# A change to a kernel

A Trainium2 kernel in raw Bass. Each change is traced through the code before it is run; then its result is given, and at the end why.

## The inputs

From the reference program:

~~~python
kernel_name = 'mk_adaln_ffn_d1_seqx_r8_67c5cd'
~~~

The reference program's inputs, by name, type and shape:

~~~text
x: float32 [64, 32, 512]
cond_512: float32 [64, 64]
L0_cond_weights: float32 [4, 32, 32, 3]
L0_cond_biases: float32 [4, 32]
L0_cond_mod_w: float32 [4, 32, 64]
L0_cond_mod_b: float32 [4, 32]
L0_ffn_lora_A: float32 [8, 16, 512]
L0_ffn_lora_B: float32 [8, 512, 16]
L0_ffn_W: float32 [512, 512]
L0_ffn_bias: float32 [512]
L0_ffn_lora_weights: float32 [8]
~~~

## The kernel

This version passes the check below. Parts that the changes do not touch are left out, as marked.

~~~python
from contextlib import ExitStack
import numpy as np
import concourse.bass as bass
from concourse import mybir
F32 = mybir.dt.float32
F32R = mybir.dt.float32r
ALU = mybir.AluOpType
ACT = mybir.ActivationFunctionType
B, C, L = 64, 32, 512
LAYERS, K, STYLE = 4, 3, 64
RANKS = 128
P = 128
POS = P // C
J = L // POS
OCT = 8
QUAD = 4
NOCT = B // OCT
HALVES = OCT // QUAD
TAPS = 6
SCALE = 1.0 / float(np.sqrt(C * K ** 2))
LORA_SCALE = 32 / 16
EPS = 1e-8
SPLIT = [(1, 0), (0, 1), (0, 0)]
BLUR = [1 / 8, 3 / 8, 3 / 8, 1 / 8]
W0T, W2T, W1F, W0F, W1T, W2F, W3F = range(7)
def build(nc, wpack, style, cols, lora_a, lora_b, wt, bias, x_blocks, x_edges, x_rows, out):
    ctx = ExitStack()
    with ctx:
        def sb(name, shape, dtype=F32):
            return ctx.enter_context(nc.sbuf_tensor(name, shape, dtype))
        def pair(name, shape):
            return [sb(f"{name}_hi", shape, F32R), sb(f"{name}_lo", shape, F32R)]
        def pb(name, shape):
            return ctx.enter_context(nc.psum_tensor(name, shape, F32))
        def sem(name):
            return ctx.enter_context(nc.semaphore(name))
        w_sb = sb("w_sb", [P, 7, K * C])
# ... lines 38 to 43 left out
        x_edge = sb("x_edge", [P, 4, B])
        x_half = [sb(f"x_half{h}", [P, QUAD, J + 2]) for h in range(HALVES)]
        blur1 = sb("blur1", [P, TAPS * C])
        blur1r = sb("blur1r", [P, TAPS * C])
        blur3r = sb("blur3r", [P, TAPS * C])
        s0t = sb("s0t", [P, 8 * C])
        s2t = sb("s2t", [P, 6 * C])
        s1t = sb("s1t", [P, 10 * C])
        s0t_pair = pair("s0t_pair", [P, 8 * C])
        s2t_pair = pair("s2t_pair", [P, 6 * C])
# ... lines 54 to 56 left out
        s1f = sb("s1f", [P, 16 * C])
        s3f = sb("s3f", [P, 10 * C])
        w3_taps = sb("w3_taps", [P, 2, C])
        sty = sb("sty", [P, LAYERS, B])
        sty2 = sb("sty2", [P, LAYERS, B])
# ... lines 62 to 65 left out
        dem3 = sb("dem3", [P, B])
        eps_col = sb("eps_col", [P, 1])
        act_warm = sb("act_warm", [P, 1])
        wsq = sb("wsq", [C, LAYERS, K, C])
        wsum2 = sb("wsum2", [C, LAYERS, C])
        wsum2r = sb("wsum2r", [C, LAYERS, POS, C])
        sc_t = sb("sc_t", [P, B])
        sc_v = sb("sc_v", [P, B])
        sc_y0 = sb("sc_y0", [P, B])
# ... lines 75 to 102 left out
        w_part = sb("w_part", [P, 2, L])
        w_fold = sb("w_fold", [P, L])
        w_total = sb("w_total", [P, L])
        ones = sb("ones", [P, P])
        ps_y = [pb(f"ps_y{h}", [P, L]) for h in range(HALVES)]
        ps_z = [pb(f"ps_z{h}", [P, L]) for h in range(HALVES)]
        ps_av = pb("ps_av", [P, L])
        ps_ay0 = pb("ps_ay0", [P, L])
        ps_h = pb("ps_h", [P, L])
        ps_h4 = pb("ps_h4", [P, L])
        LORA_BANK = [ps_ay0, ps_h, ps_h4, ps_y[1]]
        e_dram = nc.dram_tensor("edge_rows", [2, 2 * POS, B, C], F32, kind="Internal").ap()
        ld_style = sem("ld_style")
        ld_cols = sem("ld_cols")
        ld_w = sem("ld_w")
# ... lines 118 to 122 left out
        ld_x = [sem(f"ld_x{h}") for h in range(HALVES)]
        ld_r = [sem(f"ld_r{h}") for h in range(HALVES)]
        zeroed = sem("zeroed")
        taps_zeroed = sem("taps_zeroed")
        ident_zero = sem("ident_zero")
        ident_ready = sem("ident_ready")
        strip_t = sem("strip_t")
        strip_s1t = sem("strip_s1t")
        split_high = sem("split_high")
        split_low = sem("split_low")
        strip_f = sem("strip_f")
        ve = sem("ve")
        coef_ready = sem("coef_ready")
        sty_ready = sem("sty_ready")
        demod_in = sem("demod_in")
        blur3_ready = sem("blur3_ready")
        blur1_ready = sem("blur1_ready")
        sty_mm = sem("sty_mm")
        dem_mm = sem("dem_mm")
        rooted = sem("rooted")
        lora_mm = sem("lora_mm")
        lora_added = sem("lora_added")
# ... lines 145 to 150 left out
        e_in = sem("e_in")
# ... lines 152 to 181 left out
        block = ctx.enter_context(nc.Block())
        def window(strip, first, n=POS):
            return strip[:, first * C:(first + n) * C]
        def over_c(t, n=C):
            return t.unsqueeze(2).broadcast_to([P, OCT, n])
        def every_other(t, q, k0):
            return t[q, :].rearrange("c (k o) -> c k o", o=C)[:, k0:min(k0 + 5, TAPS):2, :]
        @block.sync
        def _(sp):
            sp.dma_start(style_sb[:, :], style).then_inc(ld_style, 16)
            sp.dma_start(w_sb[:, :, :].rearrange("p k f -> p (k f)"), wpack).then_inc(ld_w, 16)
            sp.dma_start(x_edge[:, :, :], x_edges).then_inc(ld_xe, 16)
            sp.dma_start(w_eff[:, :, :].rearrange("p q o -> p (q o)"), wt).then_inc(ld_wt, 16)
            sp.wait_ge(zeroed, 1)
            for h in range(HALVES):
                sp.dma_start(x_half[h][:, :, 1:1 + J], x_blocks[:, h * QUAD:(h + 1) * QUAD, :]).then_inc(ld_x[h], 16)
            for h in range(HALVES):
                sp.dma_start(r_half[h][:, :], x_rows[h * P:(h + 1) * P, :]).then_inc(ld_r[h], 16)
            def shift_taps(n):
                sp.wait_ge(h_ready, n + 1)
                sp.dma_start(taps[C:P, :, 1, :, :], taps[0:P - C, :, 0, :, :]).then_inc(taps_in, 16)
                sp.dma_start(taps[0:3 * C, 1:3, 3, :, :], taps[C:P, 0:2, 0, :, :]).then_inc(taps_in, 16)
            shift_taps(0)
            sp.wait_ge(e_rows, 1)
            for side in range(2):
                sp.dma_start(e_dram[side].rearrange("k b c -> b k c"),
                             e_out[side * B:(side + 1) * B, :, :].bitcast(F32)
                             .rearrange("b a (q c) -> b (a q) c", q=POS)).then_inc(edge_written, 16)
            def octet(i, last):
                for h in range(HALVES):
                    sp.wait_ge(y_low[h], i + 1)
                    sp.dma_start(y_half[h][0:P:P - 1, :, :, :, :].bitcast(F32).rearrange("s a q b c -> s (a q) (b c)"),
                                 e_dram[:, :, bass.ds(i * OCT + h * QUAD, QUAD), :].rearrange("s k b c -> s k (b c)")
                                 ).then_inc(ends_in[h], 16)
                    if not last:
                        sp.wait_ge(conv_mm[h], i + 1)
                        sp.dma_start(x_half[h][:, :, 1:1 + J],
                                     x_blocks[:, bass.ds((i + 1) * OCT + h * QUAD, QUAD), :]).then_inc(ld_x[h], 16)
                if not last:
                    shift_taps(i + 1)
                for h in range(HALVES):
                    sp.wait_ge(o_ready[h], i + 1)
                    sp.dma_start(out[bass.ds((i * HALVES + h) * P, P), :], o_half[h][:, :]).then_inc(stored[h], 16)
                    if not last:
                        sp.dma_start(r_half[h][:, :],
                                     x_rows[bass.ds(((i + 1) * HALVES + h) * P, P), :]).then_inc(ld_r[h], 16)
            sp.wait_ge(edge_written, 32)
            with sp.Fori(0, NOCT - 1) as i:
                octet(i, False)
            octet(NOCT - 1, True)
            for h in range(HALVES):
                sp.wait_ge(stored[h], 16 * NOCT)
        @block.gpsimd
        def _(pool):
            nc.gpsimd.memset(eps_col[:, :], EPS)
            for t in (blur3r, blur1r, blur1, s2t, s0t, s0f, s1t, s2f, s3f, s1f):
                nc.gpsimd.memset(t[:, :], 0.0)
            for h in range(HALVES):
                nc.gpsimd.memset(x_half[h][:, :, 0:J + 2:J + 1], 0.0)
            nc.gpsimd.memset(ones[:, :], 1.0).then_inc(zeroed, 1)
            strips = (s2t, s2t_pair), (s0t, s0t_pair), (s1t, s1t_pair)
            def low_strip(k):
                full, (high, low) = strips[k]
                pool.wait_ge(split_high, k + 1)
                nc.gpsimd.tensor_tensor(low[:, :], full[:, :], high[:, :].bitcast(F32),
                                        ALU.subtract).then_inc(split_low, 1)
                pool.wait_ge(split_low, k + 1)
            pool.wait_ge(zeroed, 1)
            pool.wait_ge(ld_w, 16)
            for strip, kind in ((s2t, W2T), (s0t, W0T)):
                for p in range(POS):
                    q = slice(p * C, (p + 1) * C)
                    nc.gpsimd.tensor_copy(strip[q, p * C:(p + K) * C], w_sb[q, kind, :]).then_inc(strip_t, 1)
                if strip is s2t:
                    low_strip(0)
            pool.wait_ge(strip_t, 2 * POS)
            pool.wait_ge(ld_xe, 16)
            pool.wait_ge(sty_ready, 1)
            nc.gpsimd.tensor_tensor(e_x[:, :, :], x_edge[:, :, :], sty[:, 0:1, :].broadcast_to([P, 4, B]),
                                    ALU.mult).then_inc(e_in, 1)
            pool.wait_ge(e_in, 1)
            low_strip(1)
            nc.gpsimd.memset(taps[:, 2, 0, :, :], 0.0)
            nc.gpsimd.memset(taps[:, 0, :, :, :], 0.0).then_inc(taps_zeroed, 1)
            pool.wait_ge(taps_zeroed, 1)
            low_strip(2)
            nc.gpsimd.memset(ident[:, :], 0.0).then_inc(ident_zero, 1)
            pool.wait_ge(ident_zero, 1)
            nc.gpsimd.affine_select(out=ident[:, :], in_=ident[:, :], compare_op=ALU.not_equal, fill=1.0, base=0,
                                    pattern=[[-1, P]], channel_multiplier=1).then_inc(ident_ready, 1)
            pool.wait_ge(ident_ready, 1)
            for q in range(POS):
                pool.wait_ge(w_high, q + 1)
                nc.gpsimd.tensor_tensor(w_pair[1][:, q, :], w_eff[:, q, :], w_pair[0][:, q, :].bitcast(F32),
                                        ALU.subtract).then_inc(w_low, 1)
                pool.wait_ge(w_low, q + 1)
            pool.wait_ge(lora_added, POS)
            for k in range(2):
                nc.gpsimd.tensor_tensor(w_part[:, k, :], w_eff[:, 2 * k, :], w_eff[:, 2 * k + 1, :],
                                        ALU.add).then_inc(w_parts, 1)
                pool.wait_ge(w_parts, k + 1)
            nc.gpsimd.tensor_tensor(w_fold[:, :], w_part[:, 0, :], w_part[:, 1, :], ALU.add).then_inc(wfold_ready, 1)
            pool.wait_ge(wfold_ready, 1)
            pool.wait_ge(ld_bias, 16)
            def octet(i):
                for h in range(HALVES):
                    pool.wait_ge(ld_r[h], 16 * (i + 1))
                    nc.gpsimd.tensor_tensor(r_half[h][:, :], r_half[h][:, :], bias_sb[:, :],
                                            ALU.add).then_inc(r_biased[h], 1)
                    pool.wait_ge(r_biased[h], i + 1)
            with pool.Fori(0, NOCT) as i:
                octet(i)
        @block.scalar
        def _(act):
            act.dma_start(cols_sb[:, :], cols).then_inc(ld_cols, 16)
            act.dma_start(lora_b_sb[:, :], lora_b).then_inc(ld_lora_b, 16)
            act.dma_start(lora_a_sb[:, :, :].rearrange("r j q -> r (j q)"), lora_a).then_inc(ld_lora_a, 16)
            act.dma_start(bias_sb[:, :], bias.broadcast_to([P, L])).then_inc(ld_bias, 16)
            act.wait_ge(zeroed, 1)
            nc.scalar.activation(act_warm[:, :], eps_col[:, :], ACT.Sqrt)
            act.wait_ge(ld_cols, 16)
            nc.scalar.mul(coef[:, :], cols_sb[:, 8:9], LORA_SCALE).then_inc(coef_ready, 1)
            act.wait_ge(coef_ready, 1)
            act.wait_ge(ld_lora_b, 16)
            nc.scalar.activation(lora_bc[:, :], lora_b_sb[:, :], ACT.Copy, scale=coef[:, 0:1]).then_inc(lora_ready, 1)
            def place(strip, at, src, n):
                for p in range(POS):
                    q = slice(p * C, (p + 1) * C)
                    nc.scalar.activation(strip[q, at(p) * C:(at(p) + n) * C].rearrange("c (k o) -> c k o", o=C),
                                         src(p, q), ACT.Copy).then_inc(strip_f, 1)
            def shift_taps(n):
                act.wait_ge(h_ready, n + 1)
                for q, rows, src, blocks in ((2, slice(64, P), slice(0, 64), slice(0, 3)),
                                             (2, slice(0, 64), slice(64, P), slice(1, 3)),
                                             (3, slice(96, P), slice(0, 32), slice(0, 3)),
                                             (1, slice(0, 32), slice(96, P), slice(1, 3))):
                    before = slice(blocks.start - 1, blocks.stop - 1) if blocks.start else blocks
                    nc.scalar.activation(taps[rows, blocks, q, :, :].rearrange("p g b c -> p g (b c)"),
                                         taps[src, before, 0, :, :].rearrange("p g b c -> p g (b c)"),
                                         ACT.Copy).then_inc(taps_moved, 1)
            def high(full, parts, full_sem, high_sem, n):
                act.wait_ge(full_sem, n + 1)
                nc.scalar.activation(parts[0][:, :, :, :], full[:, :, :, :], ACT.Copy).then_inc(high_sem, 1)
            def high_w(q):
                act.wait_ge(lora_added, q + 1)
                nc.scalar.activation(w_pair[0][:, q, :], w_eff[:, q, :], ACT.Copy).then_inc(w_high, 1)
            act.wait_ge(strip_t, POS)
            nc.scalar.activation(s2t_pair[0][:, :], s2t[:, :], ACT.Copy).then_inc(split_high, 1)
            act.wait_ge(ld_w, 16)
            place(s0f, lambda p: p + 3, lambda p, q: w_sb[q, W0F, :].rearrange("c (k o) -> c k o", o=C), K)
            act.wait_ge(strip_t, 2 * POS)
            nc.scalar.activation(s0t_pair[0][:, :], s0t[:, :], ACT.Copy).then_inc(split_high, 1)
            act.wait_ge(dem_mm, 1)
            nc.scalar.activation(root[:, 2, :], ps_av[:, 2 * B:3 * B], ACT.Sqrt, bias=eps_col[:, :]).then_inc(rooted, 1)
            act.wait_ge(dem_mm, 2)
            nc.scalar.activation(root[:, 0:2, :].rearrange("p l b -> p (l b)"), ps_z[1][:, 0:2 * B],
                                 ACT.Sqrt, bias=eps_col[:, :])
            nc.scalar.activation(root[:, 3, :], ps_z[1][:, 3 * B:4 * B], ACT.Sqrt,
                                 bias=eps_col[:, :]).then_inc(rooted, 1)
            place(s2f, lambda p: p + 3, lambda p, q: w_sb[q, W2F, :].rearrange("c (k o) -> c k o", o=C), K)
            act.wait_ge(strip_s1t, 1)
            nc.scalar.activation(s1t_pair[0][:, :], s1t[:, :], ACT.Copy).then_inc(split_high, 1)
            act.wait_ge(blur3_ready, 1)
            place(s3f, lambda p: p // 2 + 3, lambda p, q: every_other(blur3r, q, 3 - p + 2 * (p // 2 - 1)), 3)
            act.wait_ge(blur1_ready, 1)
            place(s1f, lambda p: 2 * p + 2, lambda p, q: blur1[q, :].rearrange("c (k o) -> c k o", o=C), TAPS)
            high_w(0)
            high_w(1)
            high_w(2)
# ... lines 351 to 353 left out
            high(full_v, a_v, av_full, av_high, 1)
            def octet(i, walk=True, start=True):
                first = isinstance(i, int) and i == 0
                for h in range(HALVES):
                    if h == 0 and walk and not first:
                        high(full_v, a_v, av_full, av_high, i + 1)
                    act.wait_ge(conv_mm[h], i + 1)
                    if not first:
                        act.wait_ge(z_mm[h], i)
                    nc.scalar.activation(y_half[h][:, 0, :, :, :].rearrange("j q b c -> j b q c"),
                                         ps_y[h][:, :].rearrange("j (b q c) -> j b q c", b=QUAD, q=POS),
                                         ACT.Copy).then_inc(y_high[h], 1)
                    if h == 0 and walk:
                        high(full_y0, a_y0, ay0_full, ay0_high, i + 1)
# ... lines 368 to 377 left out
        def _(dve):
            done = [0]
            def link(ins):
                done[0] += 1
                ins.then_inc(ve, 1)
                dve.wait_ge(ve, done[0])
            V = nc.vector
            dve.wait_ge(sty_mm, 1)
            dve.wait_ge(ld_cols, 16)
            for l in range(LAYERS):
                last = V.tensor_scalar(sty[:, l, :], ps_z[0][:, l * B:(l + 1) * B], cols_sb[:, l:l + 1], SCALE,
                                       ALU.add, ALU.mult)
            last.then_inc(sty_ready, 1)
            dve.wait_ge(ld_w, 16)
            flat = wsq[:, :, :, :].rearrange("p l k c -> p (l k c)")
            w4 = w_sb[0:C, W0F:W3F + 1, :].rearrange("p l f -> p (l f)")
            link(V.tensor_tensor(flat, w4, w4, ALU.mult))
            V.tensor_tensor(sty2[:, :, :], sty[:, :, :], sty[:, :, :], ALU.mult)
            link(V.tensor_tensor(wsum2[:, :, :], wsq[:, :, 0, :], wsq[:, :, 1, :], ALU.add))
            V.tensor_tensor(wsum2r[:, :, :, :], wsum2[:, :, :].unsqueeze(2).broadcast_to([C, LAYERS, POS, C]),
                            wsq[:, :, 2, :].unsqueeze(2).broadcast_to([C, LAYERS, POS, C]),
                            ALU.add).then_inc(demod_in, 1)
            def blur(j, *kernels, signal=None):
                for dst, kind, gain in kernels:
                    part = dst[:, j * C:(j + K) * C]
                    last = V.scalar_tensor_tensor(part, w_sb[:, kind, :], gain * BLUR[j], part, ALU.mult, ALU.add)
                if signal is None:
                    link(last)
                else:
                    last.then_inc(signal, 1)
            dve.wait_ge(zeroed, 1)
            blur(0, (blur3r, W3F, 1.0))
            V.tensor_scalar(bs_end[:, :], sty[:, 2, :], cols_sb[:, 5:6], -2.0 * BLUR[0], ALU.mult, ALU.mult)
            blur(1, (blur3r, W3F, 1.0))
            V.tensor_scalar(bs_v[:, :], sty[:, 2, :], cols_sb[:, 5:6], 2.0, ALU.mult, ALU.mult)
            blur(2, (blur3r, W3F, 1.0))
            V.tensor_scalar(bs_t[:, :], sty[:, 3, :], cols_sb[:, 6:7], None, ALU.mult)
            blur(3, (blur3r, W3F, 1.0))
            V.tensor_tensor(sc_v[:, :], sty[:, 2, :], sty[:, 1, :], ALU.mult)
            for p in range(POS):
                q = slice(p * C, (p + 1) * C)
                src = blur3r[q, :].rearrange("c (k o) -> c k o", o=C)[:, 3 - p:6 - p:2, :]
                last = V.tensor_copy(w3_taps[q, :, :], src)
            last.then_inc(blur3_ready, 1)
            blur(0, (blur1r, W1T, 2.0), (blur1, W1F, 2.0))
            dve.wait_ge(rooted, 1)
            link(V.reciprocal(dem2[:, :], root[:, 2, :]))
            link(V.tensor_tensor(sc_t[:, :], sty[:, 3, :], dem2[:, :], ALU.mult))
            def start_taps(col):
                for slot in range(2):
                    last = V.tensor_tensor(full_t[:, slot, :, :],
                                           w3_taps[:, slot, :].unsqueeze(1).broadcast_to([P, OCT, C]),
                                           over_c(sc_t[:, col]), ALU.mult)
                last.then_inc(at_full, 1)
            def low(full, parts, high_sem, ready, n):
                dve.wait_ge(high_sem, n)
                V.tensor_tensor(parts[1][:, :, :, :], full[:, :, :, :], parts[0][:, :, :, :].bitcast(F32),
                                ALU.subtract).then_inc(ready, 1)
            start_taps(slice(0, OCT))
            dve.wait_ge(rooted, 2)
            V.tensor_tensor(root01[:, :], root[:, 0, :], root[:, 1, :], ALU.mult)
            blur(1, (blur1r, W1T, 2.0), (blur1, W1F, 2.0))
            blur(2, (blur1r, W1T, 2.0), (blur1, W1F, 2.0))
            blur(3, (blur1r, W1T, 2.0), (blur1, W1F, 2.0), signal=blur1_ready)
            dve.wait_ge(blur1_ready, 1)
            for p in range(POS):
                q = slice(p * C, (p + 1) * C)
                first = {0: -2, 1: -1, 2: -1, 3: 0}[p]
                last = V.tensor_copy(s1t[q, (first + 4) * C:(first + 7) * C].rearrange("c (k o) -> c k o", o=C),
                                     every_other(blur1r, q, 4 - p + 2 * first))
            last.then_inc(strip_s1t, 1)
            def scale_av(col):
                V.tensor_tensor(full_v[:, :, :, :], ps_av[:, :].rearrange("p (s b c) -> p s b c", s=2, b=OCT),
                                sc_v[:, col].unsqueeze(1).unsqueeze(3).broadcast_to([P, 2, OCT, C]),
                                ALU.mult).then_inc(av_full, 1)
            def scale_ay0(col):
                V.tensor_tensor(full_y0[:, :, :, :], ps_ay0[:, :].rearrange("p (s b c) -> p s b c", s=2, b=OCT),
                                sc_y0[:, col].unsqueeze(1).unsqueeze(3).broadcast_to([P, 2, OCT, C]),
                                ALU.mult).then_inc(ay0_full, 1)
            def scale_h(col):
                V.tensor_tensor(taps[:, 0:2, 0, :, :], ps_h[:, :].rearrange("p (s b c) -> p s b c", s=2, b=OCT),
                                sty[:, 0, col].unsqueeze(1).unsqueeze(3).broadcast_to([P, 2, OCT, C]), ALU.mult)
                V.tensor_tensor(taps[0:C, 2, 0, :, :], ps_h4[0:C, 0:OCT * C].rearrange("p (b c) -> p b c", b=OCT),
                                sty[0:C, 0, col].unsqueeze(2).broadcast_to([C, OCT, C]),
                                ALU.mult).then_inc(h_ready, 1)
            def add_lora(q):
                dve.wait_ge(lora_mm, q + 1)
                dve.wait_ge(ld_wt, 16)
                V.tensor_tensor(w_eff[:, q, :], w_eff[:, q, :], LORA_BANK[q][:, :], ALU.add).then_inc(lora_added, 1)
            dve.wait_ge(av_mm, 1)
            scale_av(slice(0, OCT))
            V.reciprocal(dem1[:, :], root[:, 1, :])
            add_lora(0)
            link(V.reciprocal(sc_y0[:, :], root01[:, :]))
            link(V.tensor_scalar(bs_y0[:, :], dem1[:, :], cols_sb[:, 4:5], None, ALU.mult))
            V.tensor_copy(e_y0[:, 0:7:3, :], bs_y0[:, :].unsqueeze(1).broadcast_to([P, 3, B]))
# ... lines 474 to 480 left out
            for dst in (y0_left, y0_right):
                last = V.tensor_tensor(dst, dst, bs_y0[:, :].unsqueeze(1).broadcast_to(two), ALU.add)
            last.then_inc(e_stage, 1)
            dve.wait_ge(ay0_mm, 1)
            scale_ay0(slice(0, OCT))
            add_lora(1)
            add_lora(2)
            def end_stage(dst, src, scale, shift):
                eight = [P, 8, B]
                link(V.tensor_tensor(dst[:, :, :], src[:, :].rearrange("p (k b) -> p k b", b=B),
                                     scale[:, :].unsqueeze(1).broadcast_to(eight), ALU.mult))
                return V.tensor_tensor(dst[:, :, :], dst[:, :, :], shift[:, :].unsqueeze(1).broadcast_to(eight),
                                       ALU.add)
# ... lines 494 to 496 left out
            V.tensor_tensor(e_v[P - C:P, 7, :], e_v[P - C:P, 7, :], bs_end[P - C:P, :],
                            ALU.add).then_inc(e_stage, 1)
            dve.wait_ge(h_mm, 1)
            dve.wait_ge(taps_zeroed, 1)
# ... lines 501 to 503 left out
            dve.wait_ge(edge_mm, 3)
            end_stage(e_t, ps_z[1], sc_t, bs_t).then_inc(e_stage, 1)
            low(full_t, a_t, at_high, at_ready, 1)
            V.reciprocal(dem3[:, :], root[:, 3, :])
            dve.wait_ge(edge_mm, 4)
            link(V.tensor_copy(e_const[:, :], ps_z[0][:, B:2 * B]))
            V.tensor_tensor(e_diff[:, :, :], ps_z[0][:, 0:3 * B].rearrange("p (k b) -> p k b", b=B)[:, 0:3:2, :],
                            e_const[:, :].unsqueeze(1).broadcast_to(two), ALU.subtract).then_inc(e_stage, 1)
            link(V.tensor_tensor(const_rep[:, :], e_const[:, :], dem3[:, :], ALU.mult))
            dve.wait_ge(av_mm, 2)
# ... lines 514 to 524 left out
            def copy_w_total():
                dve.wait_ge(wtot_mm, 1)
                V.tensor_copy(w_total[:, :], ps_z[0][:, :]).then_inc(wtot_copied, 1)
                dve.wait_ge(wtot_copied, 1)
            def octet(i, walk=True, start=True):
                def col(n):
                    return slice(n * OCT, (n + 1) * OCT) if isinstance(n, int) else bass.ds(n * OCT, OCT)
                def row(t, h):
                    return t[:, bass.ds(i * HALVES + h, 1)]
                def add_const(h):
                    dve.wait_ge(r_biased[h], i + 1)
                    V.scalar_tensor_tensor(r_half[h][:, :], w_total[:, :], row(out_const, h), r_half[h][:, :],
                                           ALU.mult, ALU.add).then_inc(r_const[h], 1)
                def y_low_part(h):
                    dve.wait_ge(y_high[h], i + 1)
                    V.tensor_tensor(y_half[h][:, 1, :, :, :].rearrange("j q b c -> j b q c"),
                                    ps_y[h][:, :].rearrange("j (b q c) -> j b q c", b=QUAD, q=POS),
                                    y_half[h][:, 0, :, :, :].bitcast(F32).rearrange("j q b c -> j b q c"),
                                    ALU.subtract).then_inc(y_low[h], 1)
# ... lines 544 to 563 left out
                for h in range(HALVES):
# ... lines 565 to 568 left out
                    V.scalar_tensor_tensor(o_half[h][:, :], ps_z[h][:, :], row(out_scale, h), r_half[h][:, :],
                                           ALU.mult, ALU.add).then_inc(o_ready[h], 1)
                    if start and h == 0:
                        low(full_t, a_t, at_high, at_ready, i + 2)
# ... lines 573 to 577 left out
        @block.tensor
        def _(pe):
            mm = nc.tensor.matmul
            pe.wait_ge(ld_style, 16)
            for l in range(LAYERS):
                last = mm(ps_z[0][:, l * B:(l + 1) * B], style_sb[:, l * P:(l + 1) * P],
                          style_sb[:, LAYERS * P:], start=True, stop=True)
            last.then_inc(sty_mm, 1)
            def lora(q):
                mm(LORA_BANK[q][:, :], lora_a_sb[:, :, q], lora_bc[:, :],
                   start=True, stop=True).then_inc(lora_mm, 1)
            pe.wait_ge(demod_in, 1)
            for l in (2, 3, 0, 1):
                last = mm((ps_av if l == 2 else ps_z[1])[:, l * B:(l + 1) * B],
                          wsum2r[:, l, :, :].rearrange("i r o -> i (r o)"), sty2[0:C, l, :], start=True, stop=True)
                if l in (2, 1):
                    last.then_inc(dem_mm, 1)
            pe.wait_ge(lora_ready, 1)
            pe.wait_ge(ld_lora_a, 16)
            lora(0)
            lora(1)
            def walk(dst, *terms):
                passes = [(strip[pw], first, state[pm], slot) for strip, first, state, slot in terms
                          for pw, pm in (SPLIT if len(strip) == 2 else [(0, 0)])]
                for k, (strip, first, state, slot) in enumerate(passes):
                    last = mm(dst, window(strip, first), state[:, slot, :, :].rearrange("p b c -> p (b c)"),
                              start=(k == 0), stop=(k == len(passes) - 1))
                return last
            one, two = slice(0, OCT * C), slice(OCT * C, 2 * OCT * C)
            def walk_t_to_v(s2t_pair=s2t_pair, a_t=a_t):
                walk(ps_av[:, one], (s2t_pair, 0, a_t, 1))
                walk(ps_av[:, two], (s2t_pair, 2, a_t, 0)).then_inc(av_mm, 1)
            def walk_v_to_y0(s1t_pair=s1t_pair, a_v=a_v):
                walk(ps_ay0[:, one], (s1t_pair, 2, a_v, 0), (s1t_pair, 0, a_v, 1))
                walk(ps_ay0[:, two], (s1t_pair, 6, a_v, 0), (s1t_pair, 4, a_v, 1)).then_inc(ay0_mm, 1)
            def walk_y0_to_x(s0t_pair=s0t_pair, a_y0=a_y0):
                walk(ps_h4[:, one], (s0t_pair, 4, a_y0, 1))
                walk(ps_h[:, one], (s0t_pair, 0, a_y0, 0))
                walk(ps_h[:, two], (s0t_pair, 4, a_y0, 0), (s0t_pair, 0, a_y0, 1)).then_inc(h_mm, 1)
            def accumulate(*terms):
                for k, (dst, w, m) in enumerate(terms):
                    last = mm(dst, w, m, start=(k == 0), stop=(k == len(terms) - 1))
                return last
            def blocks(t, first, n, step=1):
                return t[:, first:first + (n - 1) * step + 1:step, :]
            def banked(ps, first, n, step=1):
                return blocks(ps[:, :].rearrange("p (k b) -> p k b", b=B), first, n, step)
            pe.wait_ge(strip_t, POS)
            pe.wait_ge(at_full, 1)
            walk_t_to_v([s2t], [full_t])
            pe.wait_ge(strip_f, POS)
            pe.wait_ge(e_in, 1)
            p0 = ps_y[0]
            accumulate((banked(p0, 0, 4), window(s0f, 4), blocks(e_x, 0, 4)),
                       (banked(p0, 0, 2, 2), window(s0f, 0), blocks(e_x, 1, 2, 2)),
                       (banked(p0, 1, 2, 2), window(s0f, 8), blocks(e_x, 0, 2, 2))).then_inc(edge_mm, 1)
            lora(2)
            pe.wait_ge(av_full, 1)
            pe.wait_ge(strip_s1t, 1)
            pe.wait_ge(lora_added, 1)
            walk_v_to_y0([s1t], [full_v])
            pe.wait_ge(e_stage, 1)
            pe.wait_ge(strip_f, 4 * POS)
            p1 = ps_z[0]
            accumulate((banked(p1, 0, 4), window(s1f, 4), blocks(e_y0, 2, 4)),
                       (banked(p1, 1, 3), window(s1f, 12), blocks(e_y0, 0, 3)))
            accumulate((banked(p1, 4, 4), window(s1f, 8), blocks(e_y0, 1, 4)),
                       (banked(p1, 4, 3), window(s1f, 0), blocks(e_y0, 4, 3))).then_inc(edge_mm, 1)
            lora(3)
            pe.wait_ge(ay0_full, 1)
            pe.wait_ge(lora_added, 3)
            walk_y0_to_x([s0t], [full_y0])
            pe.wait_ge(e_stage, 2)
            p2 = ps_z[1]
            accumulate((banked(p2, 0, 8), window(s2f, 4), blocks(e_v, 0, 8)),
                       (banked(p2, 0, 3), window(s2f, 0), blocks(e_v, 5, 3)),
                       (banked(p2, 5, 3), window(s2f, 8), blocks(e_v, 0, 3)),
                       (banked(p2, 4, 2), window(s2f, 0), blocks(e_v, 2, 2)),
                       (banked(p2, 2, 2), window(s2f, 8), blocks(e_v, 4, 2)),
                       (banked(p2, 6, 1), window(s2f, 0), blocks(e_v, 1, 1)),
                       (banked(p2, 1, 1), window(s2f, 8), blocks(e_v, 6, 1)),
                       ).then_inc(edge_mm, 1)
            pe.wait_ge(e_stage, 3)
            accumulate(
                       (banked(p1, 0, 3), window(s3f, 4), blocks(e_t, 0, 3)),
                       (banked(p1, 0, 3), window(s3f, 2), blocks(e_t, 5, 3)),
                       (banked(p1, 0, 1), window(s3f, 0), blocks(e_t, 3, 1)),
# ... lines 665 to 671 left out
            def turn_ends():
                pe.wait_ge(e_stage, 4)
                pe.wait_ge(ident_ready, 1)
                nc.tensor.transpose(ps_z[1][:, 0:P], e_diff[:, :, :].rearrange("p s b -> p (s b)"),
                                    ident[:, :]).then_inc(turned_mm, 1)
            def sum_w():
                pe.wait_ge(wfold_ready, 1)
                mm(ps_z[0][:, :], ones[:, :], w_fold[:, :], start=True, stop=True).then_inc(wtot_mm, 1)
            def convolve(h):
                for b in range(QUAD):
                    s = h * QUAD + b
                    for g in range(3):
                        last = mm(ps_y[h][:, b * P:(b + 1) * P], x_half[h][:, b, g:g + J],
                                  taps[:, g, :, s, :], start=(g == 0), stop=(g == 2))
                last.then_inc(conv_mm[h], 1)
            def feed_forward(h):
                for q in range(POS):
                    for k, (py, pw) in enumerate(SPLIT):
                        last = mm(ps_z[h][:, :], y_half[h][:, py, q, :, :].rearrange("j b c -> j (b c)"),
                                  w_pair[pw][:, q, :], start=(q == 0 and k == 0), stop=(q == POS - 1 and k == 2))
                last.then_inc(z_mm[h], 1)
            def octet(i, last_octet):
# ... lines 694 to 697 left out
                pe.wait_ge(ld_x[0], 16 * (i + 1))
                pe.wait_ge(taps_in, 32 * (i + 1))
                pe.wait_ge(taps_moved, 4 * (i + 1))
                convolve(0)
                if first_octet:
                    turn_ends()
                if not last_octet:
                    pe.wait_ge(av_ready, i + 1)
                    walk_v_to_y0()
                if first_octet:
                    pe.wait_ge(lora_added, POS)
                pe.wait_ge(ld_x[1], 16 * (i + 1))
                convolve(1)
                if first_octet:
# ... lines 712 to 727 left out
_OUT = (B, C, L)
def kernel(**inputs):
# ... lines 730 to 737 left out
    wpack = np.tile(np.stack(kinds, 1).reshape(C, 7 * K * C), (POS, 1))
# ... lines 739 to 742 left out
    cols = np.concatenate([np.tile(a["L0_cond_mod_b"].T, (POS, 1)), np.tile(a["L0_cond_biases"].T, (POS, 1)), lw], 1)
# ... lines 744 to 757 left out
    args = [nc.dram_tensor(k, v.shape, F32, kind="ExternalInput").ap() for k, v in arrays.items()]
    res = nc.dram_tensor("out", (B * C, L), F32, kind="ExternalOutput").ap()
# ... lines 760 to 763 left out
~~~

## The check

Each version is built for the chip and then run in the instruction-level simulator with its race detector on. The run must end, and the outputs must be finite and agree with the reference within bounds. A version can fail by a data race, a semaphore race, a deadlock, NaN or inf, wrong values, a read of memory that it has not written, or a refusal by the build. The simulator fills memory that was never written with NaN and refuses most reads of bytes that still belong to an earlier tile. The race detector takes semaphore waits and drains, with what follows from them, as order. Queue order serves between TensorE's matmuls and transposes, except in the row-tile case below; on another engine it does not order a compute instruction's write after an earlier compute instruction's read, whatever the distance. It also counts as data races, when nothing orders them, two engines on one PSUM bank and 32-partition quadrant, reads included; two matmuls from different row tiles of one tiling mode into one bank and quadrant; and two Pool instructions in which different Q7 cores both read or both write the same 16 partitions, the cores being counted from each operand's start partition. A wait on an engine's compute instruction covers its earlier compute instructions. Most reads of SBUF or PSUM bytes last written under another tensor's name are refused, padding included.

## Change 1, to the kernel above

~~~diff
--- before.py
+++ after.py
@@ -44,6 +44,7 @@
         x_edge = sb("x_edge", [P, 4, B])
         x_half = [sb(f"x_half{h}", [P, QUAD, J + 2]) for h in range(HALVES)]
         blur1 = sb("blur1", [P, TAPS * C])
+        w1_blur = sb("w1_blur", [P, 2, K * C])
         blur1r = sb("blur1r", [P, TAPS * C])
         blur3r = sb("blur3r", [P, TAPS * C])
         s0t = sb("s0t", [P, 8 * C])
@@ -66,9 +67,7 @@
         dem3 = sb("dem3", [P, B])
         eps_col = sb("eps_col", [P, 1])
         act_warm = sb("act_warm", [P, 1])
-        wsq = sb("wsq", [C, LAYERS, K, C])
-        wsum2 = sb("wsum2", [C, LAYERS, C])
-        wsum2r = sb("wsum2r", [C, LAYERS, POS, C])
+        wsq = sb("wsq", [C, LAYERS, K, POS, C])
         sc_t = sb("sc_t", [P, B])
         sc_v = sb("sc_v", [P, B])
         sc_y0 = sb("sc_y0", [P, B])
@@ -103,6 +102,7 @@
         w_part = sb("w_part", [P, 2, L])
         w_fold = sb("w_fold", [P, L])
         w_total = sb("w_total", [P, L])
+        warm = sb("warm", [P, L], F32R)
         ones = sb("ones", [P, P])
         ps_y = [pb(f"ps_y{h}", [P, L]) for h in range(HALVES)]
         ps_z = [pb(f"ps_z{h}", [P, L]) for h in range(HALVES)]
@@ -110,7 +110,7 @@
         ps_ay0 = pb("ps_ay0", [P, L])
         ps_h = pb("ps_h", [P, L])
         ps_h4 = pb("ps_h4", [P, L])
-        LORA_BANK = [ps_ay0, ps_h, ps_h4, ps_y[1]]
+        LORA_BANK = [ps_h, ps_h4, ps_y[1], ps_y[0]]
         e_dram = nc.dram_tensor("edge_rows", [2, 2 * POS, B, C], F32, kind="Internal").ap()
         ld_style = sem("ld_style")
         ld_cols = sem("ld_cols")
@@ -123,6 +123,7 @@
         ld_x = [sem(f"ld_x{h}") for h in range(HALVES)]
         ld_r = [sem(f"ld_r{h}") for h in range(HALVES)]
         zeroed = sem("zeroed")
+        warm_ready = sem("warm_ready")
         taps_zeroed = sem("taps_zeroed")
         ident_zero = sem("ident_zero")
         ident_ready = sem("ident_ready")
@@ -135,8 +136,11 @@
         coef_ready = sem("coef_ready")
         sty_ready = sem("sty_ready")
         demod_in = sem("demod_in")
+        squared = sem("squared")
         blur3_ready = sem("blur3_ready")
-        blur1_ready = sem("blur1_ready")
+        w3_ready = sem("w3_ready")
+        blur1_step = sem("blur1_step")
+        blur1r_ready = sem("blur1r_ready")
         sty_mm = sem("sty_mm")
         dem_mm = sem("dem_mm")
         rooted = sem("rooted")
@@ -186,6 +190,8 @@
             return t.unsqueeze(2).broadcast_to([P, OCT, n])
         def every_other(t, q, k0):
             return t[q, :].rearrange("c (k o) -> c k o", o=C)[:, k0:min(k0 + 5, TAPS):2, :]
+        def repeated(kind):
+            return w_sb[0:C, kind, :].rearrange("c (k o) -> c k o", o=C).unsqueeze(2).broadcast_to([C, K, POS, C])
         @block.sync
         def _(sp):
             sp.dma_start(style_sb[:, :], style).then_inc(ld_style, 16)
@@ -233,12 +239,14 @@
                 sp.wait_ge(stored[h], 16 * NOCT)
         @block.gpsimd
         def _(pool):
+            nc.gpsimd.memset(warm[:, :].bitcast(F32), 0.0).then_inc(warm_ready, 1)
+            nc.gpsimd.memset(ones[:, :], 1.0)
             nc.gpsimd.memset(eps_col[:, :], EPS)
             for t in (blur3r, blur1r, blur1, s2t, s0t, s0f, s1t, s2f, s3f, s1f):
                 nc.gpsimd.memset(t[:, :], 0.0)
             for h in range(HALVES):
-                nc.gpsimd.memset(x_half[h][:, :, 0:J + 2:J + 1], 0.0)
-            nc.gpsimd.memset(ones[:, :], 1.0).then_inc(zeroed, 1)
+                last = nc.gpsimd.memset(x_half[h][:, :, 0:J + 2:J + 1], 0.0)
+            last.then_inc(zeroed, 1)
             strips = (s2t, s2t_pair), (s0t, s0t_pair), (s1t, s1t_pair)
             def low_strip(k):
                 full, (high, low) = strips[k]
@@ -248,18 +256,29 @@
                 pool.wait_ge(split_low, k + 1)
             pool.wait_ge(zeroed, 1)
             pool.wait_ge(ld_w, 16)
-            for strip, kind in ((s2t, W2T), (s0t, W0T)):
+            def place(strip, kind):
                 for p in range(POS):
                     q = slice(p * C, (p + 1) * C)
                     nc.gpsimd.tensor_copy(strip[q, p * C:(p + K) * C], w_sb[q, kind, :]).then_inc(strip_t, 1)
-                if strip is s2t:
-                    low_strip(0)
-            pool.wait_ge(strip_t, 2 * POS)
+            place(s2t, W2T)
+            pool.wait_ge(strip_t, POS)
             pool.wait_ge(ld_xe, 16)
             pool.wait_ge(sty_ready, 1)
             nc.gpsimd.tensor_tensor(e_x[:, :, :], x_edge[:, :, :], sty[:, 0:1, :].broadcast_to([P, 4, B]),
                                     ALU.mult).then_inc(e_in, 1)
             pool.wait_ge(e_in, 1)
+            place(s0t, W0T)
+            pool.wait_ge(strip_t, 2 * POS)
+            for k in range(2):
+                nc.gpsimd.tensor_scalar(w1_blur[:, k, :], w_sb[:, W1F, :], 2.0 * BLUR[k], None,
+                                        ALU.mult).then_inc(blur1_step, 1)
+            pool.wait_ge(blur1_step, 2)
+            for j in range(len(BLUR)):
+                part = blur1[:, j * C:(j + K) * C]
+                nc.gpsimd.tensor_tensor(part, part, w1_blur[:, 1 if j in (1, 2) else 0, :],
+                                        ALU.add).then_inc(blur1_step, 1)
+                pool.wait_ge(blur1_step, 3 + j)
+            low_strip(0)
             low_strip(1)
             nc.gpsimd.memset(taps[:, 2, 0, :, :], 0.0)
             nc.gpsimd.memset(taps[:, 0, :, :, :], 0.0).then_inc(taps_zeroed, 1)
@@ -325,26 +344,39 @@
             def high_w(q):
                 act.wait_ge(lora_added, q + 1)
                 nc.scalar.activation(w_pair[0][:, q, :], w_eff[:, q, :], ACT.Copy).then_inc(w_high, 1)
-            act.wait_ge(strip_t, POS)
-            nc.scalar.activation(s2t_pair[0][:, :], s2t[:, :], ACT.Copy).then_inc(split_high, 1)
             act.wait_ge(ld_w, 16)
             place(s0f, lambda p: p + 3, lambda p, q: w_sb[q, W0F, :].rearrange("c (k o) -> c k o", o=C), K)
-            act.wait_ge(strip_t, 2 * POS)
-            nc.scalar.activation(s0t_pair[0][:, :], s0t[:, :], ACT.Copy).then_inc(split_high, 1)
             act.wait_ge(dem_mm, 1)
             nc.scalar.activation(root[:, 2, :], ps_av[:, 2 * B:3 * B], ACT.Sqrt, bias=eps_col[:, :]).then_inc(rooted, 1)
+            act.wait_ge(blur3_ready, 1)
+            for p in range(POS):
+                q = slice(p * C, (p + 1) * C)
+                nc.scalar.activation(w3_taps[q, :, :],
+                                     blur3r[q, :].rearrange("c (k o) -> c k o", o=C)[:, 3 - p:6 - p:2, :],
+                                     ACT.Copy).then_inc(w3_ready, 1)
+            for l, kind in ((3, W3F), (0, W0F), (1, W1T)):
+                nc.scalar.activation(wsq[:, l, :, :, :], repeated(kind), ACT.Square).then_inc(squared, 1)
             act.wait_ge(dem_mm, 2)
             nc.scalar.activation(root[:, 0:2, :].rearrange("p l b -> p (l b)"), ps_z[1][:, 0:2 * B],
                                  ACT.Sqrt, bias=eps_col[:, :])
             nc.scalar.activation(root[:, 3, :], ps_z[1][:, 3 * B:4 * B], ACT.Sqrt,
                                  bias=eps_col[:, :]).then_inc(rooted, 1)
+            act.wait_ge(blur1r_ready, 1)
+            for p in range(POS):
+                q = slice(p * C, (p + 1) * C)
+                first = {0: -2, 1: -1, 2: -1, 3: 0}[p]
+                nc.scalar.activation(s1t[q, (first + 4) * C:(first + 7) * C].rearrange("c (k o) -> c k o", o=C),
+                                     every_other(blur1r, q, 4 - p + 2 * first), ACT.Copy).then_inc(strip_s1t, 1)
+            act.wait_ge(blur1_step, 2 + len(BLUR))
+            place(s1f, lambda p: 2 * p + 2, lambda p, q: blur1[q, :].rearrange("c (k o) -> c k o", o=C), TAPS)
+            act.wait_ge(strip_t, POS)
+            nc.scalar.activation(s2t_pair[0][:, :], s2t[:, :], ACT.Copy).then_inc(split_high, 1)
             place(s2f, lambda p: p + 3, lambda p, q: w_sb[q, W2F, :].rearrange("c (k o) -> c k o", o=C), K)
-            act.wait_ge(strip_s1t, 1)
+            act.wait_ge(strip_t, 2 * POS)
+            nc.scalar.activation(s0t_pair[0][:, :], s0t[:, :], ACT.Copy).then_inc(split_high, 1)
+            act.wait_ge(strip_s1t, POS)
             nc.scalar.activation(s1t_pair[0][:, :], s1t[:, :], ACT.Copy).then_inc(split_high, 1)
-            act.wait_ge(blur3_ready, 1)
             place(s3f, lambda p: p // 2 + 3, lambda p, q: every_other(blur3r, q, 3 - p + 2 * (p // 2 - 1)), 3)
-            act.wait_ge(blur1_ready, 1)
-            place(s1f, lambda p: 2 * p + 2, lambda p, q: blur1[q, :].rearrange("c (k o) -> c k o", o=C), TAPS)
             high_w(0)
             high_w(1)
             high_w(2)
@@ -382,21 +414,17 @@
                 ins.then_inc(ve, 1)
                 dve.wait_ge(ve, done[0])
             V = nc.vector
+            dve.wait_ge(ld_w, 16)
+            w2 = repeated(W2F)
+            V.tensor_tensor(wsq[:, 2, :, :, :], w2, w2, ALU.mult).then_inc(demod_in, 1)
             dve.wait_ge(sty_mm, 1)
             dve.wait_ge(ld_cols, 16)
             for l in range(LAYERS):
                 last = V.tensor_scalar(sty[:, l, :], ps_z[0][:, l * B:(l + 1) * B], cols_sb[:, l:l + 1], SCALE,
                                        ALU.add, ALU.mult)
             last.then_inc(sty_ready, 1)
-            dve.wait_ge(ld_w, 16)
-            flat = wsq[:, :, :, :].rearrange("p l k c -> p (l k c)")
-            w4 = w_sb[0:C, W0F:W3F + 1, :].rearrange("p l f -> p (l f)")
-            link(V.tensor_tensor(flat, w4, w4, ALU.mult))
-            V.tensor_tensor(sty2[:, :, :], sty[:, :, :], sty[:, :, :], ALU.mult)
-            link(V.tensor_tensor(wsum2[:, :, :], wsq[:, :, 0, :], wsq[:, :, 1, :], ALU.add))
-            V.tensor_tensor(wsum2r[:, :, :, :], wsum2[:, :, :].unsqueeze(2).broadcast_to([C, LAYERS, POS, C]),
-                            wsq[:, :, 2, :].unsqueeze(2).broadcast_to([C, LAYERS, POS, C]),
-                            ALU.add).then_inc(demod_in, 1)
+            dve.wait_ge(sty_ready, 1)
+            V.tensor_tensor(sty2[:, :, :], sty[:, :, :], sty[:, :, :], ALU.mult).then_inc(demod_in, 1)
             def blur(j, *kernels, signal=None):
                 for dst, kind, gain in kernels:
                     part = dst[:, j * C:(j + K) * C]
@@ -412,14 +440,8 @@
             V.tensor_scalar(bs_v[:, :], sty[:, 2, :], cols_sb[:, 5:6], 2.0, ALU.mult, ALU.mult)
             blur(2, (blur3r, W3F, 1.0))
             V.tensor_scalar(bs_t[:, :], sty[:, 3, :], cols_sb[:, 6:7], None, ALU.mult)
-            blur(3, (blur3r, W3F, 1.0))
+            blur(3, (blur3r, W3F, 1.0), signal=blur3_ready)
             V.tensor_tensor(sc_v[:, :], sty[:, 2, :], sty[:, 1, :], ALU.mult)
-            for p in range(POS):
-                q = slice(p * C, (p + 1) * C)
-                src = blur3r[q, :].rearrange("c (k o) -> c k o", o=C)[:, 3 - p:6 - p:2, :]
-                last = V.tensor_copy(w3_taps[q, :, :], src)
-            last.then_inc(blur3_ready, 1)
-            blur(0, (blur1r, W1T, 2.0), (blur1, W1F, 2.0))
             dve.wait_ge(rooted, 1)
             link(V.reciprocal(dem2[:, :], root[:, 2, :]))
             link(V.tensor_tensor(sc_t[:, :], sty[:, 3, :], dem2[:, :], ALU.mult))
@@ -433,19 +455,14 @@
                 dve.wait_ge(high_sem, n)
                 V.tensor_tensor(parts[1][:, :, :, :], full[:, :, :, :], parts[0][:, :, :, :].bitcast(F32),
                                 ALU.subtract).then_inc(ready, 1)
+            dve.wait_ge(w3_ready, POS)
             start_taps(slice(0, OCT))
+            blur(0, (blur1r, W1T, 2.0))
             dve.wait_ge(rooted, 2)
             V.tensor_tensor(root01[:, :], root[:, 0, :], root[:, 1, :], ALU.mult)
-            blur(1, (blur1r, W1T, 2.0), (blur1, W1F, 2.0))
-            blur(2, (blur1r, W1T, 2.0), (blur1, W1F, 2.0))
-            blur(3, (blur1r, W1T, 2.0), (blur1, W1F, 2.0), signal=blur1_ready)
-            dve.wait_ge(blur1_ready, 1)
-            for p in range(POS):
-                q = slice(p * C, (p + 1) * C)
-                first = {0: -2, 1: -1, 2: -1, 3: 0}[p]
-                last = V.tensor_copy(s1t[q, (first + 4) * C:(first + 7) * C].rearrange("c (k o) -> c k o", o=C),
-                                     every_other(blur1r, q, 4 - p + 2 * first))
-            last.then_inc(strip_s1t, 1)
+            blur(1, (blur1r, W1T, 2.0))
+            blur(2, (blur1r, W1T, 2.0))
+            blur(3, (blur1r, W1T, 2.0), signal=blur1r_ready)
             def scale_av(col):
                 V.tensor_tensor(full_v[:, :, :, :], ps_av[:, :].rearrange("p (s b c) -> p s b c", s=2, b=OCT),
                                 sc_v[:, col].unsqueeze(1).unsqueeze(3).broadcast_to([P, 2, OCT, C]),
@@ -467,7 +484,6 @@
             dve.wait_ge(av_mm, 1)
             scale_av(slice(0, OCT))
             V.reciprocal(dem1[:, :], root[:, 1, :])
-            add_lora(0)
             link(V.reciprocal(sc_y0[:, :], root01[:, :]))
             link(V.tensor_scalar(bs_y0[:, :], dem1[:, :], cols_sb[:, 4:5], None, ALU.mult))
             V.tensor_copy(e_y0[:, 0:7:3, :], bs_y0[:, :].unsqueeze(1).broadcast_to([P, 3, B]))
@@ -481,6 +497,7 @@
             for dst in (y0_left, y0_right):
                 last = V.tensor_tensor(dst, dst, bs_y0[:, :].unsqueeze(1).broadcast_to(two), ALU.add)
             last.then_inc(e_stage, 1)
+            add_lora(0)
             dve.wait_ge(ay0_mm, 1)
             scale_ay0(slice(0, OCT))
             add_lora(1)
@@ -578,6 +595,11 @@
         @block.tensor
         def _(pe):
             mm = nc.tensor.matmul
+            def keep_warm(n):
+                for _ in range(n):
+                    mm(ps_ay0[:, :], warm[:, 0:P], warm[:, :], start=True, stop=True)
+            pe.wait_ge(warm_ready, 1)
+            keep_warm(5)
             pe.wait_ge(ld_style, 16)
             for l in range(LAYERS):
                 last = mm(ps_z[0][:, l * B:(l + 1) * B], style_sb[:, l * P:(l + 1) * P],
@@ -586,16 +608,17 @@
             def lora(q):
                 mm(LORA_BANK[q][:, :], lora_a_sb[:, :, q], lora_bc[:, :],
                    start=True, stop=True).then_inc(lora_mm, 1)
-            pe.wait_ge(demod_in, 1)
-            for l in (2, 3, 0, 1):
-                last = mm((ps_av if l == 2 else ps_z[1])[:, l * B:(l + 1) * B],
-                          wsum2r[:, l, :, :].rearrange("i r o -> i (r o)"), sty2[0:C, l, :], start=True, stop=True)
-                if l in (2, 1):
-                    last.then_inc(dem_mm, 1)
+            keep_warm(7)
+            pe.wait_ge(demod_in, 2)
+            def sum_squares(dst, l):
+                for k in range(K):
+                    last = mm(dst[:, l * B:(l + 1) * B], wsq[:, l, k, :, :].rearrange("i r o -> i (r o)"),
+                              sty2[0:C, l, :], start=(k == 0), stop=(k == K - 1))
+                return last
+            sum_squares(ps_av, 2).then_inc(dem_mm, 1)
             pe.wait_ge(lora_ready, 1)
             pe.wait_ge(ld_lora_a, 16)
             lora(0)
-            lora(1)
             def walk(dst, *terms):
                 passes = [(strip[pw], first, state[pm], slot) for strip, first, state, slot in terms
                           for pw, pm in (SPLIT if len(strip) == 2 else [(0, 0)])]
@@ -625,29 +648,33 @@
             pe.wait_ge(strip_t, POS)
             pe.wait_ge(at_full, 1)
             walk_t_to_v([s2t], [full_t])
+            for n, l in enumerate((3, 0, 1)):
+                pe.wait_ge(squared, n + 1)
+                last = sum_squares(ps_z[1], l)
+            last.then_inc(dem_mm, 1)
             pe.wait_ge(strip_f, POS)
             pe.wait_ge(e_in, 1)
             p0 = ps_y[0]
             accumulate((banked(p0, 0, 4), window(s0f, 4), blocks(e_x, 0, 4)),
                        (banked(p0, 0, 2, 2), window(s0f, 0), blocks(e_x, 1, 2, 2)),
                        (banked(p0, 1, 2, 2), window(s0f, 8), blocks(e_x, 0, 2, 2))).then_inc(edge_mm, 1)
-            lora(2)
+            lora(1)
             pe.wait_ge(av_full, 1)
-            pe.wait_ge(strip_s1t, 1)
-            pe.wait_ge(lora_added, 1)
+            pe.wait_ge(strip_s1t, POS)
             walk_v_to_y0([s1t], [full_v])
             pe.wait_ge(e_stage, 1)
-            pe.wait_ge(strip_f, 4 * POS)
+            pe.wait_ge(strip_f, 2 * POS)
             p1 = ps_z[0]
             accumulate((banked(p1, 0, 4), window(s1f, 4), blocks(e_y0, 2, 4)),
                        (banked(p1, 1, 3), window(s1f, 12), blocks(e_y0, 0, 3)))
             accumulate((banked(p1, 4, 4), window(s1f, 8), blocks(e_y0, 1, 4)),
                        (banked(p1, 4, 3), window(s1f, 0), blocks(e_y0, 4, 3))).then_inc(edge_mm, 1)
-            lora(3)
+            lora(2)
             pe.wait_ge(ay0_full, 1)
-            pe.wait_ge(lora_added, 3)
+            pe.wait_ge(lora_added, 2)
             walk_y0_to_x([s0t], [full_y0])
             pe.wait_ge(e_stage, 2)
+            pe.wait_ge(strip_f, 3 * POS)
             p2 = ps_z[1]
             accumulate((banked(p2, 0, 8), window(s2f, 4), blocks(e_v, 0, 8)),
                        (banked(p2, 0, 3), window(s2f, 0), blocks(e_v, 5, 3)),
@@ -657,7 +684,9 @@
                        (banked(p2, 6, 1), window(s2f, 0), blocks(e_v, 1, 1)),
                        (banked(p2, 1, 1), window(s2f, 8), blocks(e_v, 6, 1)),
                        ).then_inc(edge_mm, 1)
+            lora(3)
             pe.wait_ge(e_stage, 3)
+            pe.wait_ge(strip_f, 4 * POS)
             accumulate(
                        (banked(p1, 0, 3), window(s3f, 4), blocks(e_t, 0, 3)),
                        (banked(p1, 0, 3), window(s3f, 2), blocks(e_t, 5, 3)),
@@ -698,14 +727,14 @@
                 pe.wait_ge(ld_x[0], 16 * (i + 1))
                 pe.wait_ge(taps_in, 32 * (i + 1))
                 pe.wait_ge(taps_moved, 4 * (i + 1))
+                if first_octet:
+                    pe.wait_ge(lora_added, POS)
                 convolve(0)
                 if first_octet:
                     turn_ends()
                 if not last_octet:
                     pe.wait_ge(av_ready, i + 1)
                     walk_v_to_y0()
-                if first_octet:
-                    pe.wait_ge(lora_added, POS)
                 pe.wait_ge(ld_x[1], 16 * (i + 1))
                 convolve(1)
                 if first_octet:
~~~

### Trace

1. Hunks in order.
- `w1_blur` is added. `wsq` grows to `[C, LAYERS, K, POS, C]`, and `wsum2` and `wsum2r` go.
- `warm` (F32R) is added. `LORA_BANK` becomes `[ps_h, ps_h4, ps_y[1], ps_y[0]]`.
- Semaphores `warm_ready`, `squared`, `w3_ready`, `blur1_step`, `blur1r_ready` are added and `blur1_ready` goes. The helper `repeated` is added.
- Pool: `warm` and `ones` are set first; `e_in` moves before the s0t placement; Pool builds `blur1`; `low_strip(0)` moves later.
- ACT: takes over w3_taps, three squares and s1t, and its placements become s0f, s1f, s2f, s3f.
- DVE: squares layer 2 early, loses the blur1 and copy loops, and does `add_lora(0)` later.
- PE: warm matmuls into `ps_ay0`, three-matmul `sum_squares`, moved `lora` calls, new `strip_f` counts, and an earlier `lora_added` wait in octet.

2. Is `warm` legal and written? Pool writes it whole through `warm[:, :].bitcast(F32)`, then increments `warm_ready`; PE does `pe.wait_ge(warm_ready, 1)` first. The output is `[P, 512]` F32, one bank, and stationary is 128 columns. An F32-typed write into an F32R operand also occurs in the DMA to `y_half[h]...bitcast(F32)`, which `feed_forward` consumes. Whether the builder asks more of a memset producer, the Trainium skill does not say; a small residue remains. Net growth is 2048 + 768 + 2048 bytes per partition; the total cannot be formed from the printed lines.

3. Does `ps_ay0` collide? The warm matmuls write it on PE; its first reader is DVE `scale_ay0`, after `ay0_mm` 1. Between them `walk_v_to_y0` starts its own group with `start=True`, on the same engine and full-height rows. PE matmuls complete in program order, as the Trainium skill's TensorE page states. The removed `pe.wait_ge(lora_added, 1)` guarded a LoRA result in this bank; none lives there now.

4. Are the squares right? Old `w4` took kinds 3 to 6, so layers 0, 1, 2, 3 meant W0F, W1T, W2F, W3F. New: layer 2 uses `W2F`; ACT does `((3, W3F), (0, W0F), (1, W1T))`. Each matmul reads `wsq[:, l, k, :, :]` as `[32, 128]`, repeated over POS, and K = 3 taps accumulate with start at k=0. This equals the old sum. Groups for 3, 0, 1 in `ps_z[1]` follow each other completely, so a later start clearing bank bits harms no open group. The output patterns have three free dims, like the removed `wsum2r` write.

5. `demod_in`: DVE increments at wsq layer 2 and at sty2; PE waits for 2. sty2 reads sty after `dve.wait_ge(sty_ready, 1)`, so the same-engine read is guarded. `squared` reaches 1, 2, 3, and PE waits n + 1 before each layer.

6. Does the new PE order deadlock? PE: `dem_mm` 1, lora(0), then `at_full` 1. DVE needs `rooted` 1 (ACT, after `dem_mm` 1) and `w3_ready` 4 (ACT, after `blur3_ready`, which DVE sends before its `rooted` wait). So `at_full` comes. ACT then does the squares without waiting; PE walks T, takes `squared` 1 to 3 and sends `dem_mm` 2; ACT sends `rooted` 2; DVE ends with `blur1r_ready`; ACT places s1t. No cycle appears.

7. Banks there: `walk_t_to_v` overwrites `ps_av` columns that ACT read for `root[:, 2, :]`. `at_full` follows `rooted` 1, so that read is ordered. `p2` reuses `ps_z[1]` after `e_stage` 2, which follows DVE's `rooted` 2.

8. DVE chains: blur3r step 3 signals `blur3_ready`, which only ACT reads, after the wait. `sc_v` is covered by the later `link` on dem2. blur1r steps 0, 1, 2 link and step 3 follows them. `root01` is covered by blur links before its reciprocal.

9. Pool's blur1: tensor_scalar k=0, 1 give `blur1_step` 1, 2; wait 2; j=0 gives 3, j=1 gives 4, j=3 gives 6, each waited because the parts overlap. Factors are 2·1/8 for j=0, 3 and 2·3/8 for j=1, 2, matching BLUR. All operands start at partition 0. The placements started at 0, 32, 64, 96, so cores differ from full-width operations; `pool.wait_ge(strip_t, POS)`, the `e_in` wait and `strip_t` 2·POS separate the two kinds. ACT waits 2 + 4 = 6 before reading.

10. ACT s1t: first = -2, -1, -1, 0 gives k0 = 0, 1, 0, 1, each three blocks. `strip_s1t` rises to 4; PE and ACT both wait POS. The zero background precedes it through ACT's `zeroed` wait.

11. `strip_f`: s0f 4, s1f 8, s2f 12, s3f 16. PE waits 4 before p0, 8 before the s1f groups, 12 before s2f, 16 before s3f. All match.

12. Moving `e_in` before s0t removes an implied order: who now orders PE's s0t read in `walk_y0_to_x([s0t], ...)`? PE has waited `strip_f` 8; ACT's s1f placement follows `blur1_step` 6; Pool reaches that only after `strip_t` 8. The chain holds transitively.

13. The same question for the strip pairs. Pool order is now low_strip(0), low_strip(1), `taps_zeroed`, low_strip(2), ident. DVE waits `taps_zeroed` before `e_stage` 3, which PE awaits before the s3f edges, so low parts of s2t and s0t are ordered for the paired walks after them. s1t's low part precedes `ident_ready`, awaited in `turn_ends` before `walk_v_to_y0()`. The high parts precede the low ones by `split_high`, whose sequence s2t, s0t, s1t on ACT agrees with `strips`. Pool waits `split_high` 1 after `blur1_step` 6, which is what ACT needs: no cycle.

14. LoRA banks. lora(0) to `ps_h` and lora(1) to `ps_h4` are read by add_lora(0), (1); PE waits `lora_added` 2 before `walk_y0_to_x` rewrites both. lora(2) goes to `ps_y[1]`, first otherwise written in `convolve(1)`. lora(3) overwrites `ps_y[0]`, which held p0's result. The p0 readers are among lines partly left out, but they feed e_y0 before `e_stage` 1, and PE has `e_stage` 2 before lora(3). `convolve(0)` now follows `lora_added` POS, so DVE's read of `ps_y[0]` is finished; `convolve(1)` follows too.

15. Liveness of LoRA: add_lora(2) needs lora(2), behind `e_stage` 1 and `strip_f` 8, both ahead of it. add_lora(3) stands in a left-out line; lora(3) needs only `e_stage` 2 and `strip_f` 12, not `e_stage` 3. If it sits after the printed e_v stage, nothing cycles. ACT's `high_w(0)` comes after all strip placements, so `strip_f` 16 does not depend on it.

16. No fault has been found. The riskiest moved access is PE's s0t read, closed by `act.wait_ge(blur1_step, 2 + len(BLUR))` before s1f and `pe.wait_ge(strip_f, 2 * POS)`; next is lora(3) into `ps_y[0]`, closed by the early `lora_added` wait. Residual doubt lies in the hidden add_lora(3) position and the F32R memset. The forecast is a pass.

Verdict before the run: it passes the check (chance of passing: 87 in 100).

### Result

The version passed the check.

## Why change 1 passed

A near version failed with a data race:

~~~text
RaceCondition: Serialization hazard (Pool instruction with Q7 core 0 reading SBUF partitions 32-47 then Pool instruction with Q7 core 2 reading SBUF partitions 32-47): the earlier instruction is Pool instruction #20 and engine Pool is only synchronized with Pool instructions through #18 when the current instruction issues; two Q7 cores both reading, or both writing, the same 16 SBUF partitions at the same time can corrupt data and hang the Pool engine (seen on trn2 hardware). Make the Pool engine wait for the earlier instruction's completion before it issues the current one.
Earlier instruction:
[cut]
~~~

From that version to this one (the hunks that bear on the fault; 6 others are left out):

~~~diff
--- before.py
+++ after.py
@@ -260,4 +262,5 @@
                     nc.gpsimd.tensor_copy(strip[q, p * C:(p + K) * C], w_sb[q, kind, :]).then_inc(strip_t, 1)
             place(s2t, W2T)
+            pool.wait_ge(strip_t, POS)
             pool.wait_ge(ld_xe, 16)
             pool.wait_ge(sty_ready, 1)
~~~

The easiest break was on Pool, where the order of work changed. `place(s2t, W2T)` copies `w_sb[q, kind, :]` in four pieces starting at partitions 0, 32, 64 and 96. Cores are counted from each operand's start, so in the piece at 32 core 0 reads partitions 32-47 of `w_sb`. The `e_x` product that follows starts at 0, so there core 2 reads partitions 32-47, of `x_edge` and `sty`. Different tensors do not help: the rule concerns two Q7 cores reading, or both writing, the same 16 partitions. The rule is stated by the check and the message.

`pool.wait_ge(strip_t, POS)` makes Pool wait for all four copies, four increments, before it issues that product. The near version lacks this line; its waits there are only on `ld_xe` and `sty_ready`, which cover none of the copies. Its message reports core 0 then core 2 reading partitions 32-47, with Pool synchronized only through #18 and the earlier instruction #20. The pair is likely the copy at partition 32 and the `e_x` product; the message is cut before naming them.

The later boundaries hold likewise: the wait on `e_in` before `place(s0t, W0T)`, then `pool.wait_ge(strip_t, 2 * POS)` before the full-width `w1_blur` work.

The trace in hindsight. The forecast was right. Step 9 decided it: it set the starts 0, 32, 64, 96 against full-width operations and quoted `pool.wait_ge(strip_t, POS)`. Step 16 ranked the s0t read and lora(3) as riskier; the near run points at the Pool boundary of step 9.

The counts recompute: growth 2048 + 768 + 2048 bytes, `blur1_step` up to 6, `strip_f` 4, 8, 12, 16.

Steps 14 and 15 rested on left-out lines: the readers of p0 and the place of add_lora(3). Step 2 left the F32R memset open. The pass settles these doubts for the build and simulator; a run on a chip is not run.

To carry over. When Pool work is reordered so that a full-width operation follows copies starting at partitions 32, 64 or 96, count the Q7 cores from each operand's start and look for a Pool wait on the copies' completion, even if the tensors differ.
